# A change to a kernel

A Trainium2 kernel in raw Bass. Each change is traced through the code before it is run; then its result is given, and at the end why.

## The inputs

From the reference program:

~~~python
kernel_name = 'mk_adaln_d1_jaxref_r4_9f3fa3'
~~~

The reference program's inputs, by name, type and shape:

~~~text
L0_attn_x: float32 [1, 4096, 256]
L0_attn_mem: float32 [64, 256]
L0_attn_wq: float32 [256, 256]
L0_attn_wk: float32 [256, 256]
L0_attn_wv: float32 [256, 256]
L0_attn_wo: float32 [256, 256]
L0_attn_w1: float32 [1024, 256]
L0_attn_b1: float32 [1024]
L0_attn_w2: float32 [256, 1024]
L0_attn_b2: float32 [256]
L0_attn_lin1: float32 [256, 256]
L0_attn_lin2: float32 [256, 256]
L0_attn_alpha: float32 []
L0_attn_theta: float32 []
L0_ffn_wg: float32 [64, 256]
L0_ffn_shared_w1: float32 [1536, 256]
L0_ffn_shared_w2: float32 [256, 768]
L0_ffn_expert_w1: float32 [64, 1536, 256]
L0_ffn_expert_w2: float32 [64, 256, 768]
L0_c: float32 [1, 256]
L0_wmod: float32 [256, 1536]
~~~

## The kernel

This version passes the check below. Parts that the changes do not touch are left out, as marked.

~~~python
import math
from contextlib import ExitStack
import concourse.bass as bass
from concourse import mybir
F32 = mybir.dt.float32
F32R = mybir.dt.float32r
BF16 = mybir.dt.bfloat16
I32 = mybir.dt.int32
U32 = mybir.dt.uint32
ALU = mybir.AluOpType
ACT = mybir.ActivationFunctionType
AX = mybir.AxisListType.X
P = 128
D = 256
DC = D // P
HID = 1024
HC = HID // P
HEADS = 4
DH = D // HEADS
MEM = 64
TOKENS = 4096
TILES = TOKENS // P
CH = 512
TPC = CH // P
CHUNKS = TOKENS // CH
E = 64
TOPK = 8
HELD = 5
FFN = 768
FC = FFN // P
CAP = 160
CAP_B = CAP - P
QUAD = 4
RING = 8
REST = CAP - P
PIECE = 768
ROW = D + E + 1
NEG = -1e30
EPS = 1e-5
F32_EPS = 1.1920929e-07
HEAD_AT = [0, 2, 1, 3]
W2T_AT = [1, 2, 0, 7]
def wait_past(engine, sem, value):
    if isinstance(value, int) and value <= 0:
        return
    engine.wait_ge(sem, value)
def wait_apart(engine, sem, value, passed):
    engine.wait_ge(sem, value)
    engine.sem_inc(passed, 1)
def flat(a):
    names = "abcd"[:len(a.shape) - 1]
    return a.rearrange(f"p {' '.join(names)} -> p ({' '.join(names)})")
def mm_split(nc, out, w, x, first, last):
    pairs = ((w[0], x[0]), (w[0], x[1]), (w[1], x[0]))
    for i, (a, b) in enumerate(pairs):
        ins = nc.tensor.matmul(out, a, b, start=first and i == 0, stop=last and i == 2, skip_group_check=True)
    return ins
class Sems:
    def __init__(self, nc, prefix):
        self.nc, self.prefix, self.made = nc, prefix, {}
    def __call__(self, name):
        if name not in self.made:
            self.made[name] = self.nc.alloc_semaphore(self.prefix + name)
        return self.made[name]
    def clear(self, *others):
        self.nc.clear_and_free_semaphores([s for sems in (self, *others) for s in sems.made.values()])
        self.nc.all_engine_barrier()
RSQRT_STEPS = 3
RSQRT_OPS = 3 + 3 * RSQRT_STEPS
# ... lines 70 to 82 left out
LINE = 256
SHIFT = 192
UNIT = 32
ROW_BYTES = -(-ROW * 4 // UNIT) * UNIT
def to_line(nc, where, name, used):
    over = used % LINE
    if over:
        where.enter_context(nc.sbuf_tensor(name, [P, (LINE - over) // 4], F32))
def shared_buffers(nc, ctx, inner):
    def sb(where, name, shape, dt=F32):
        return where.enter_context(nc.sbuf_tensor(name, shape, dt))
# ... lines 94 to 106 left out
def first_xT(buf):
    return buf["early"][:, 3 * HID:4 * HID]
def cut(pair, *at):
    return tuple(t[at] for t in pair)
def memory_stage(nc, T, buf, psum, S):
    with ExitStack() as ctx:
        def sb(name, shape, dt=F32):
            return ctx.enter_context(nc.sbuf_tensor("a_" + name, shape, dt))
        def split(name, shape):
            return sb(name + "_high", shape, F32R), sb(name + "_low", shape, F32R)
# ... lines 117 to 169 left out
        with ExitStack() as at_first:
            raw = [at_first.enter_context(nc.sbuf_tensor(f"a_raw{i}", [P, HID], F32))[:] for i in range(8)]
# ... lines 172 to 175 left out
        MOD_BANK = (7, 0, 6)
# ... lines 177 to 180 left out
        def bank(b, n=CH):
            return psum[b][:, 0:n]
        def halves(w):
            a = w[:].rearrange("p a b -> p (a b)")
            return a[:, 0:HID], a[:, HID:2 * HID]
        def mm(out, lhsT, rhs, first, last):
            return nc.tensor.matmul(out, lhsT, rhs, start=first, stop=last, skip_group_check=True)
        LAST = TILES
        def tiles(eng, body):
            for n in range(4):
                body(n, n, n // 2)
            with eng.Fori(1, TILES // 4) as i:
                for q in range(4):
                    body(i * 4 + q, q, i * 2 + q // 2)
            body(LAST, 0, LAST // 2)
        slots = T["slots"].rearrange("(e r) d -> r e d", e=E)
        CLEARED = E // (TILES // 2)
        def known(n, least):
            return not isinstance(n, int) or n >= least
# ... lines 200 to 204 left out
            def load_chunk(c):
                sp.dma_start(x_pre[c], x_chunks[c]).then_inc(S(f"x_pre{c}"), 16)
# ... lines 207 to 231 left out
            def step(n, p):
                sp.wait_ge(S("xn"), n) if known(n, 1) else sp.wait_ge(S("xm"), 1)
                sp.dma_start(x_in[p][:], x_rows[bass.ds((n + 1) * P, P), :]).then_inc(S(f"x_in{p}"), 16)
                keep_xT(n)
                keep_swaT(n - 1)
            def keep_xT(n):
                if known(n, 1):
                    sp.wait_ge(S("xT"), n + 1)
                    sp.dma_start(T["xT"][bass.ds((n - 1) * P, P), :], flat(xT[:])).then_inc(S("xT_out"), 16)
            def keep_swaT(n):
                if known(n, 1):
                    sp.wait_ge(S("swaT"), n + 1)
                    sp.dma_start(T["swaT"][bass.ds((n - 1) * P, P), :], flat(swaT[:])).then_inc(S("swaT_out"), 16)
            def clear_slots(i):
                part = bass.ds(i * CLEARED, CLEARED)
                for half, rows in enumerate((P, CAP_B)):
                    sp.dma_start(slots[half * P:half * P + rows, part, :],
                                 fill[0:rows, half, :].unsqueeze(1).to_broadcast([rows, CLEARED, ROW]))\
                        .then_inc(S("slots_out"), 16)
# ... lines 251 to 319 left out
            def weight_low(i, name, raw, pair):
                pool.wait_ge(S("w_high"), i)
                pool.tensor_tensor(flat(pair[1][:]), flat(raw[:]), flat(pair[0][:]).bitcast(F32), ALU.subtract)\
                    .then_inc(S(name), 1)
            def sums(m):
                pool.wait_ge(S("dz"), 2 * m + 2)
                if m is LAST:
                    pool.wait_ge(S("dz_low"), 2 * LAST + 2)
                wait_past(pool, S("dz_sum"), m)
                pool.tensor_tensor(dz_sum[:], dz_sum[:], dz[:], ALU.add).then_inc(S("dz_sum"), 1)
# ... lines 330 to 367 left out
            def weight_high(name, raw, high):
                act.wait_ge(S(name), 16)
                act.copy(high, raw).then_inc(S("w_high"), 1)
            def turned(n):
                act.wait_ge(S("xT_mm"), n + 1)
                wait_past(act, S("qk_mm"), n)
                wait_past(act, S("xT_out"), (n - 1) * 16)
                act.copy(flat(xT[:]), bank(6, D)).then_inc(S("xT"), 1)
                wait_past(act, S("z_mm"), 2 * n)
                act.copy(flat(xTs[0][:]), bank(6, D)).then_inc(S("xT_high"), 1)
            def normalise(n, p, loads):
                act.wait_ge(S(f"x_in{p}"), loads * 16)
                m = n - 1
                act.activation(psum[6][:, D:2 * D], x_in[p][:], ACT.Identity, scale=rstd[:, bass.ds(m, 1)],
                               bias=offset[:, bass.ds(m, 1)]).then_inc(S("xn"), 1)
            def error_high(m, pm):
                act.wait_ge(S("e"), m + 1)
                wait_past(act, S("dW_mm"), 4 * m - 4 - 4 * pm)
                act.copy(es[pm][0][:], e[:]).then_inc(S("e_high"), 1)
                act.wait_ge(S("eT_mm"), m + 1)
                wait_past(act, S("dh_mm"), 2 * m)
                act.copy(flat(eT[0][:]), bank(2, D)).then_inc(S("eT_high"), 1)
                wait_past(act, S("swaT_out"), (m - 1) * 16)
                act.copy(flat(swaT[:]), psum[2][:, D:2 * D]).then_inc(S("swaT"), 1)
# ... lines 392 to 405 left out
            def kept(w):
                act.activation(flat(w[:]), flat(w[:]), ACT.Copy, scale=keep[:, 0:1]).then_inc(S("kept"), 1)
# ... lines 408 to 499 left out
        def _(dve):
            def weight_low(i, raw, pair):
                dve.wait_ge(S("w_high"), i)
                dve.tensor_tensor(pair[1], raw, pair[0].bitcast(F32), ALU.subtract).then_inc(S("w_low"), 1)
            def statistics(c):
                dve.wait_ge(S(f"x_pre{c}"), 16)
                for t in range(TPC):
                    ins = dve.bn_stats(stats[:, c * TPC + t, :], x_pre[c][:, t, :])
                ins.then_inc(S("stats"), 1)
                dve.wait_ge(S("stats"), c + 1)
                for t in range(c * TPC, (c + 1) * TPC):
                    ins = dve.bn_aggr(moments[:, t, :], stats[:, t, :])
                ins.then_inc(S("moments"), 1)
# ... lines 513 to 519 left out
            def modulation(j):
                dve.wait_ge(S("mod_mm"), j + 1)
                dve.tensor_copy(flat(mod[:, 2 * j:2 * j + 2, :]), bank(MOD_BANK[j])).then_inc(S("mod_copied"), 1)
            def deviations(call, chunks, part=range(RSQRT_OPS)):
                cols = slice(chunks[0] * TPC, (chunks[-1] + 1) * TPC)
                dve.wait_ge(S("moments"), chunks[-1] + 1)
                inverse_sqrt(dve, S("rstd"), call, rstd[:, cols], moments[:, cols, 1], half[:, cols], part)
                if part[-1] == RSQRT_OPS - 1:
                    dve.scalar_tensor_tensor(out=offset[:, cols], in0=moments[:, cols, 0], scalar=-1.0, in1=rstd[:, cols],
                                             op0=ALU.mult, op1=ALU.mult).then_inc(S("offset"), 1)
            def modulate(n):
                dve.wait_ge(S("xn"), n)
                xn = psum[6][:, D:2 * D]
                dve.tensor_tensor(xn, xn, mod[:, 1, :], ALU.mult).then_inc(S("xm_scaled"), 1)
                dve.wait_ge(S("xT_mm"), n)
                dve.wait_ge(S("xm_low"), n)
                dve.wait_ge(S("xm_scaled"), n)
                dve.tensor_tensor(xm[:], xn, mod[:, 0, :], ALU.add).then_inc(S("xm"), 1)
            def turned_low(n):
                dve.wait_ge(S("xT_high"), n + 1)
                wait_past(dve, S("z_mm"), 2 * n)
                dve.tensor_tensor(flat(xTs[1][:]), bank(6, D), flat(xTs[0][:]).bitcast(F32), ALU.subtract)\
                   .then_inc(S("xT_low"), 1)
            def error_low(m, pm):
                dve.wait_ge(S("e_high"), m + 1)
                dve.tensor_tensor(es[pm][1][:], e[:], es[pm][0][:].bitcast(F32), ALU.subtract)\
                   .then_inc(S("e_low"), 1)
                dve.wait_ge(S("eT_high"), m + 1)
                wait_past(dve, S("dh_mm"), 2 * m)
                dve.wait_ge(S("swaT"), m + 1)
                dve.tensor_tensor(flat(eT[1][:]), bank(2, D), flat(eT[0][:]).bitcast(F32), ALU.subtract)\
                   .then_inc(S("eT_low"), 1)
            def grad_z(m):
                dve.wait_ge(S("gp"), m + 1)
                wait_past(dve, S("dz_high"), 2 * m)
                wait_past(dve, S("dz_low"), 2 * m)
                wait_past(dve, S("dz_sum"), m)
                for g in range(2):
                    dve.wait_ge(S("dh_mm"), 2 * m + g + 1)
                    dve.tensor_tensor(dz[:, g * CH:(g + 1) * CH], bank((7, 0)[g]), gp[:, g * CH:(g + 1) * CH],
                                      ALU.mult).then_inc(S("dz"), 1)
            def grad_z_low(m, pm):
                for g in range(2):
                    dve.wait_ge(S("dz_high"), 2 * m + g + 1)
                    c = slice(g * CH, (g + 1) * CH)
                    dve.tensor_tensor(dzs[pm][1][:, c], dz[:, c], dzs[pm][0][:, c].bitcast(F32), ALU.subtract)\
                       .then_inc(S("dz_low"), 1)
            def gather_dW(b, into, banks, js=range(4)):
                for j in js:
                    part = into[:, j // 2, (j % 2) * CH:(j % 2 + 1) * CH]
                    dve.wait_ge(S("dW_mm"), 4 * b + j + 1)
                    wait_past(dve, S("dW"), 4 * b + j - 7)
                    dve.tensor_tensor(part, part, bank(banks[j]), ALU.add).then_inc(S("dW"), 1)
            def less_swa():
                return dve.scalar_tensor_tensor(out=e[:], in0=swa[:], scalar=theta[:, 0:1], in1=e[:],
                                                op0=ALU.mult, op1=ALU.add)
            def body(n, q, pairs):
# ... lines 577 to 591 left out
                for s in range(HEADS):
                    wait_past(dve, S("prob_exp"), n)
                    wait_apart(dve, S("s_mm"), n + 1, S("passed_dve"))
                    ins = dve.tensor_tensor_reduce(
                        out=logit[:, s, :], in0=psum[3 + s // 2][:, (s % 2) * D:(s % 2 + 1) * D], in1=masks[:, mask, :],
                        scale=float(DH) ** -0.5, scalar=-3e38, op0=ALU.add, op1=ALU.max, accum_out=peak[:, s:s + 1])
                    if s % 2:
                        ins.then_inc(S("peak"), 1)
# ... lines 600 to 694 left out
            def w1_low(j):
                k, part = j // 2, slice((j % 2) * CH, (j % 2 + 1) * CH)
                weight_low(7 + j, dW1T[:, k, part], (w1T[0][:, k, part], w1T[1][:, k, part]))
# ... lines 698 to 712 left out
            def modulations(js):
                pe.wait_ge(S("cond_w"), 1)
                for j in js:
                    pe.wait_ge(S(f"wmod_in{j}"), 16)
                    for k in range(DC):
                        ins = mm(bank(MOD_BANK[j]), cond_w[:, k, :], wmod[j][:, k, :], k == 0, k == DC - 1)
                    ins.then_inc(S("mod_mm"), 1)
            def turn(out, src):
                return nc.tensor.transpose(out, src, ident[:])
            def turn_x(n):
                pe.wait_ge(S("xm"), n + 1)
                wait_past(pe, S("zb"), 2 * n)
                for k in range(DC):
                    ins = turn(psum[6][:, k * P:(k + 1) * P], xm[:, k * P:(k + 1) * P])
                ins.then_inc(S("xT_mm"), 1)
            def turn_error(m):
                pe.wait_ge(S("e"), m + 1)
                pe.wait_ge(S("probT_hi"), m + 1)
                for k in range(DC):
                    turn(psum[2][:, k * P:(k + 1) * P], e[:, k * P:(k + 1) * P])
                for k in range(DC):
                    ins = turn(psum[2][:, D + k * P:D + (k + 1) * P], swa[:, k * P:(k + 1) * P])
                ins.then_inc(S("eT_mm"), 1)
            def backward(m):
                pe.wait_ge(S("eT_low"), m + 1)
                if not known(m, 1):
                    pe.wait_ge(S("w2n_low"), 1)
                for g in range(2):
                    for k in range(DC):
                        ins = mm_split(nc, bank((7, 0)[g]), cut(eT, slice(None), k, slice(None)),
                                       cut(w2n, slice(None), k, slice(g * CH, (g + 1) * CH)), k == 0, k == DC - 1)
                    ins.then_inc(S("dh_mm"), 1)
# ... lines 745 to 778 left out
            def values(n):
                wait_past(pe, S("probT_lo"), n)
                pe.wait_ge(S("xT_low"), n + 1)
                if not known(n, 1):
                    pe.wait_ge(S("w_low"), 3)
                for k in range(DC):
                    ins = mm_split(nc, bank(1, D), cut(xTs, slice(None), k, slice(None)),
                                   cut(wv, slice(None), k, slice(None)), k == 0, k == DC - 1)
                ins.then_inc(S("v_mm"), 1)
            def hidden_layer(n, g, ks):
                for k in ks:
                    ins = mm_split(nc, bank(5 + g), cut(xTs, slice(None), k, slice(None)),
                                   cut(w1T, slice(None), k, slice(g * CH, (g + 1) * CH)), k == 0, k == DC - 1)
                if ks[-1] == DC - 1:
                    ins.then_inc(S("z_mm"), 1)
# ... lines 794 to 886 left out
            def last_w1(at, t, first, last):
                for j in range(4):
                    ins = mm_split(nc, bank(3 + j),
                                   cut(xms[at], slice(None), slice((j // 2) * P, (j // 2 + 1) * P)),
                                   cut(dzs[t], slice(None), slice((j % 2) * CH, (j % 2 + 1) * CH)), first, last)
                    if last:
                        ins.then_inc(S("dW_mm"), 1)
                    yield j
                if not last:
                    ins.then_inc(S("dW1_even" if first else "dW1_odd"), 1)
            def turn_w2(groups):
                for g in groups:
                    for b in range(4):
                        j, k = 2 * g + b // 2, b % 2
                        nc.tensor.matmul(psum[W2T_AT[g]][:, b * P:(b + 1) * P], dW2[:, k, j * P:(j + 1) * P], ident[:],
                                         is_transpose=True, start=b == 0, stop=False, skip_group_check=True)
# ... lines 903 to 933 left out
def token_stage(nc, ctx, T, buf, psum, S):
    def sb(name, shape, dt=F32):
        return ctx.enter_context(nc.sbuf_tensor("b_" + name, shape, dt))
    def split(name, shape):
        return sb(name + "_high", shape, F32R), sb(name + "_low", shape, F32R)
# ... lines 939 to 947 left out
    before = sb("before", [P, P], BF16)
# ... lines 949 to 985 left out
    def bank(b, n=CH):
        return psum[b][:, 0:n]
    def mm(out, lhsT, rhs, first, last):
        return nc.tensor.matmul(out, lhsT, rhs, start=first, stop=last, skip_group_check=True)
    def wide(a, n):
        return a.unsqueeze(2).to_broadcast([P, TPC, n])
    def rows_of(a):
        return a.unsqueeze(1).to_broadcast([P, TPC, D])
    def block_of(a, k):
        return a[:, :, k * P:(k + 1) * P]
    def by_tile(a):
        return a.rearrange("p (t n) -> p t n", t=TPC)
# ... lines 998 to 1011 left out
    BANK_Z = range(8)
    AHEAD = 2
    LIN2_BANK, LIN2_FIRST = (7, 0), (7, 2)
    BANK_FIRST = [3, 4, 5, 6] + W2T_AT
    BANK_SH = [2, 3, 4, 5, 6, 7, 0, 1, 2, 3, 4, 5]
    BANK_LAST = [3, 4, 2, 1, 7, 0, 5, 6, 3, 4, 2, 1]
    BANK_END = [2, 3, 4, 5, 0, 1, 6, 7, 2, 3, 4, 5]
    LAST = CHUNKS - 1
    LIST = 16 * TPC * TOPK
    def sent(c, p):
        return (c - 2 + p) * (LIST // 2)
    def sync(sp, first_weights):
        def tiles(c):
            return bass.ds(c * TPC, TPC)
        def load_xT(c):
            wait_past(sp, S("xT_low"), c - 1)
            sp.dma_start(xT[:], xT_tiles[:, tiles(c), :]).then_inc(S("xT_in"), 16)
        def load_swaT(c):
            wait_past(sp, S("parts"), c)
            sp.dma_start(swaT[:], swaT_tiles[:, tiles(c), :]).then_inc(S("swaT_in"), 16)
        def load(c):
            wait_past(sp, S("x2"), c)
            sp.dma_start(x[:], x_rows[:, tiles(c), :]).then_inc(S("x_in"), 16)
        def store(c):
            sp.wait_ge(S("base"), 2 * c)
            sp.dma_start(out_rows[:, tiles(c - 1), :], base[:]).then_inc(S("base_out"), 16)
# ... lines 1038 to 1069 left out
        def tokens(c, row, p=None):
            if p is not None and (not isinstance(c, int) or c > 2):
                wait_apart(pool, S(f"row_out{p}"), sent(c, p), S("passed_pool"))
            pool.tensor_copy(row[:, :, D + E:ROW].bitcast(I32), token[:].unsqueeze(2)).then_inc(S("row_id"), 1)
            wait_apart(pool, S("row_id"), c, S("passed_pool"))
            pool.tensor_scalar(token[:], token[:], float(CH), None, ALU.add).then_inc(S("token"), 1)
            wait_apart(pool, S("token"), c, S("passed_pool"))
        def pace(c, k):
            at = (None, ("sh_mm", (c - 1) * 2 * FC + 9), ("sh_mm", c * 2 * FC), ("so_mm", 2 * c),
                  ("z_mm", (c + 1) * HC + 5), ("lin_mm", (c + 1) * 4 + 1), ("om_mm", (c + 1) * 2 + 1),
                  ("om_mm", (c + 1) * 2 + 2))[k]
            if at:
                wait_apart(pool, S(at[0]), at[1], S("passed_pool"))
        def scatter(c, row, index, ks, done, step=None):
            wait_apart(pool, S("weight"), c, S("passed_pool"))
            wait_apart(pool, S("row_x"), c, S("passed_pool"))
            wait_apart(pool, S("index"), c, S("passed_pool"))
            for k in ks:
                if step:
                    step(c, k)
                scatter_rows(pool, T, row, index, (k,), last_slot, done)
        last_slot = pool.to_reg(E * CAP - 1)
        pool.wait_ge(S("s1_low"), len(s1_raw))
        def routed_chunk(c, p, step):
            tokens(c, row[p], p)
            scatter(c, row[p], index[p], range(TOPK), lambda k: S(f"row_out{p}"), step)
# ... lines 1096 to 1100 left out
        def pace_last(c, k):
            at = (None, ("sh_mm", (c - 1) * 2 * FC + 5), ("sh_mm", (c - 1) * 2 * FC + 10), ("gate_mm", c + 1),
                  ("so_mm", 2 * c - 1))[k]
            if at:
                pool.wait_ge(S(at[0]), at[1])
# ... lines 1106 to 1113 left out
    def scalar(act):
        def turned_rows(c, banks):
            for g in range(2):
                act.wait_ge(S("hT_mm"), 2 * c - 1 + g)
                act.copy(hT[:, :, g * D:(g + 1) * D],
                         bank(banks[g]).rearrange("p (k t) -> p k t", k=DC)).then_inc(S("hT"), 1)
        def late(c):
            act.wait_ge(S("hT"), 2 * c)
            act.copy(flat(hTs[0][:]), flat(hT[:])).then_inc(S("hT_high"), 1)
            act.wait_ge(S("lg"), c)
            act.activation(gate[:], lg[:], ACT.Exp).then_inc(S("gate_exp"), 1)
        def copy_rows(c, hm, row, p):
            wait_past(act, S(f"row_out{p}"), sent(c, p))
            act.copy(row[:, :, 0:D], hm[:]).then_inc(S("row_x"), 1)
        def gT_high(c, j):
            act.wait_ge(S("gT"), (c - 1) * FC + j + 1)
            act.copy(gTs[0][:, j, :], gT[:, j, :]).then_inc(S("gT_high"), 1)
        def silu(c, banks, j):
            act.wait_ge(S("sh_mm"), (c - 1) * 2 * FC + 2 * j + 1)
            wait_past(act, S("gT"), (c - 1) * FC + max(j - 1, 0))
            act.activation(sil[j % 2], bank(banks[2 * j]), ACT.Silu).then_inc(S("sil"), 1)
        def late_shared(c, banks):
            for j in range(FC):
                silu(c, banks, j)
                if j > 0:
                    gT_high(c, j - 1)
            gT_high(c, FC - 1)
        def x_high(c):
            act.wait_ge(S("xT_in"), 16 * c)
            wait_past(act, S("z_mm"), c * HC)
            act.copy(xTs[0][:], xT[:]).then_inc(S("xT_high"), 1)
        def body(c, after, more, p=None):
# ... lines 1146 to 1201 left out
    def vector(dve):
        def clamps():
            dve.tensor_scalar(mod[:, 4, :], mod[:, 4, :], 1.0, None, ALU.add)
            clamp = hm
            for j, g in enumerate((2, 5)):
                dve.scalar_tensor_tensor(out=clamp[:, j, :], in0=mod[:, g, :], scalar=-1.0, in1=mod[:, g, :],
                                         op0=ALU.mult, op1=ALU.max).then_inc(S("clamped"), 1)
                dve.wait_ge(S("clamped"), 3 * j + 1)
                dve.tensor_scalar(clamp[:, j, :], clamp[:, j, :], 0.25, None, ALU.max)
                dve.tensor_scalar(mod[:, g, :], mod[:, g, :], 0.0, 2.0, ALU.is_ge, ALU.mult)\
                   .then_inc(S("clamped"), 1)
# ... lines 1213 to 1217 left out
        def low(out, raw, high):
            return dve.tensor_tensor(out, raw, high.bitcast(F32), ALU.subtract)
        def x_low(c):
            dve.wait_ge(S("xT_high"), c)
            low(xTs[1][:], xT[:], xTs[0][:]).then_inc(S("xT_low"), 1)
        def h2_low(c):
            for g in range(4):
                dve.wait_ge(S("h2_high"), c * HC + 2 * g + 2)
                part = slice(2 * g, 2 * g + 2)
                low(flat(h2[1][:, part, :]), flat(hidden[:, part, :]), flat(h2[0][:, part, :]))\
                    .then_inc(S("h2_low"), 1)
        def scores(c, at):
            lp = bank(at, TPC * E).rearrange("p (t e) -> p t e", t=TPC)
            dve.wait_ge(S("gate_mm"), c)
            dve.tensor_reduce(lmax[:], lp, AX, ALU.max).then_inc(S("lmax"), 1)
            dve.wait_ge(S("lmax"), c)
            dve.tensor_tensor(lg[:], lp, wide(lmax[:], E), ALU.subtract).then_inc(S("lg"), 1)
        def hT_low(c):
            dve.wait_ge(S("hT_high"), c)
            low(flat(hTs[1][:]), flat(hT[:]), flat(hTs[0][:])).then_inc(S("hT_low"), 1)
        def route(c, row, p=None):
# ... lines 1239 to 1245 left out
            for t in range(TPC):
                ins = dve.max(top[:, t, :], gate[:, t, :])
            ins.then_inc(S("top"), 1)
            wait_apart(dve, S("top"), c, S("passed_dve"))
# ... lines 1250 to 1253 left out
            dve.wait_ge(S("rest"), c)
            dve.tensor_scalar(wsum[:], wsum[:], F32_EPS, None, ALU.max)
            dve.tensor_scalar(chosen_b[:], rest[:], 0.0, None, ALU.is_lt)
            dve.tensor_scalar(chosen[:], rest[:], 0.0, None, ALU.is_lt).then_inc(S("chosen"), 1)
            dve.wait_ge(S("chosen"), c)
            dve.reciprocal(wrec[:], wsum[:]).then_inc(S("wrec"), 1)
            dve.wait_ge(S("wrec"), c)
            if p is not None:
                wait_past(dve, S(f"row_out{p}"), sent(c, p))
            dve.tensor_tensor(row[:, :, D:D + E], gate[:], wide(wrec[:], E), ALU.mult).then_inc(S("weight"), 1)
        def slots_of(c, index, p=None):
            dve.wait_ge(S("rank_mm"), c)
            for t in range(TPC):
                wait_past(dve, S("carry"), (c - 1) * TPC + t)
                dve.tensor_tensor(rank[:, t, :], psum[1][:, D + t * E:D + (t + 1) * E], carry[:], ALU.add)\
                   .then_inc(S("rank"), 1)
                dve.wait_ge(S("rank"), (c - 1) * TPC + t + 1)
                dve.tensor_tensor(carry[:], carry[:], psum[1][:, t * E:(t + 1) * E], ALU.add)\
                   .then_inc(S("carry"), 1)
            dve.scalar_tensor_tensor(out=fits[:], in0=rank[:], scalar=float(CAP), in1=chosen[:],
                                     op0=ALU.is_lt, op1=ALU.mult)
            dve.tensor_tensor(slot[:], slot_base[:].unsqueeze(1).to_broadcast([P, TPC, E]), rank[:], ALU.subtract)\
               .then_inc(S("fits"), 1)
            dve.wait_ge(S("fits"), c)
            dve.tensor_tensor(slot[:], slot[:], fits[:], ALU.mult).then_inc(S("slot"), 1)
            wait_apart(dve, S("slot"), c, S("passed_dve"))
            for t in range(TPC):
                ins = dve.max(slot8[:, t, :], slot[:, t, :])
            ins.then_inc(S("slot8"), 1)
            dve.wait_ge(S("slot8"), c)
            if p is not None:
                wait_past(dve, S(f"row_out{p}"), sent(c, p))
            dve.tensor_scalar(index[:], slot8[:], -1.0, float(E * CAP), ALU.mult, ALU.add).then_inc(S("index"), 1)
        def merge(c):
            dve.wait_ge(S("gated"), 4 * c + 2)
            dve.tensor_tensor(g1[:], g1[:], swaT[:], ALU.mult)
            dve.wait_ge(S("gated"), 4 * c + 4)
            dve.tensor_tensor(g2[:], g2[:], om[:], ALU.mult).then_inc(S("parts"), 1)
            dve.wait_ge(S("parts"), c + 1)
            dve.tensor_tensor(g1[:], g1[:], g2[:], ALU.add).then_inc(S("merged"), 1)
        def gT_low(c, j):
            dve.wait_ge(S("gT_high"), (c - 1) * FC + j + 1)
            low(gTs[1][:, j, :], gT[:, j, :], gTs[0][:, j, :]).then_inc(S("gT_low"), 1)
        def gated(c, banks, j):
            dve.wait_ge(S("sil"), (c - 1) * FC + j + 1)
            dve.wait_ge(S("sh_mm"), (c - 1) * 2 * FC + 2 * j + 2)
            wait_past(dve, S("so_mm"), (c - 1) * 2)
            dve.tensor_tensor(gT[:, j, :], bank(banks[2 * j + 1]), sil[j % 2], ALU.mult).then_inc(S("gT"), 1)
        def shared(c, banks):
            for j in range(FC):
                gated(c, banks, j)
                if j > 0:
                    gT_low(c, j - 1)
            gT_low(c, FC - 1)
        def base_rows(c, merges, x2, base=base):
            dve.wait_ge(S("merged"), merges)
            for g in range(2):
                dve.wait_ge(S("so_mm"), 2 * c - 1 + g)
                if not isinstance(c, int) or c < CHUNKS:
                    wait_past(dve, S("base_out"), (c - 1) * 16)
                dve.tensor_tensor(base[:, 2 * g:2 * g + 2, :], bank(6 + g).rearrange("p (t d) -> p t d", t=2),
                                  mod[:, 5, :].unsqueeze(1).to_broadcast([P, 2, D]), ALU.mult)\
                   .then_inc(S("base_raw"), 1)
                dve.wait_ge(S("base_raw"), 2 * c - 1 + g)
                dve.tensor_tensor(base[:, 2 * g:2 * g + 2, :], base[:, 2 * g:2 * g + 2, :],
                                  x2[:, 2 * g:2 * g + 2, :], ALU.add).then_inc(S("base"), 1)
        def residual(c, x2, hm, last):
            dve.wait_ge(S("x_in"), 16 * (c + 1))
            for g in range(2):
                dve.wait_ge(S("mT_mm"), 2 * c + g + 1)
                if g == 0 and not last:
                    wait_past(dve, S("base"), 2 * c)
                dve.tensor_tensor(x2[:, 2 * g:2 * g + 2, :], bank((5 if last else 2) + g).rearrange("p (t d) -> p t d", t=2),
                                  mod[:, 2, :].unsqueeze(1).to_broadcast([P, 2, D]), ALU.mult)\
                   .then_inc(S("x2_raw"), 1)
            dve.wait_ge(S("x2_raw"), 2 * c + 2)
            dve.tensor_tensor(x2[:], x2[:], x[:], ALU.add).then_inc(S("x2"), 1)
            dve.wait_ge(S("x2"), c + 1)
            for t in range(TPC):
                ins = dve.bn_stats(stats[:, t, :], x2[:, t, :])
            ins.then_inc(S("stats"), 1)
            wait_apart(dve, S("stats"), c + 1, S("passed_dve"))
            for t in range(TPC):
                ins = dve.bn_aggr(moments[:, t, :], stats[:, t, :])
            ins.then_inc(S("moments"), 1)
            dve.wait_ge(S("moments"), c + 1)
            inverse_sqrt(dve, S("rstd"), c, rstd[:], moments[:, :, 1], half[:])
            if not last:
                wait_past(dve, S("hT_mm"), 2 * c)
                wait_past(dve, S("row_x"), c)
            for t in range(TPC):
                ins = dve.tensor_scalar(hm[:, t, :], x2[:, t, :], moments[:, t, 0:1], rstd[:, t:t + 1],
                                        ALU.subtract, ALU.mult)
            ins.then_inc(S("hn"), 1)
            dve.wait_ge(S("hn"), c + 1)
            dve.tensor_tensor(hm[:], hm[:], rows_of(mod[:, 4, :]), ALU.mult).then_inc(S("hscaled"), 1)
            dve.wait_ge(S("hscaled"), c + 1)
            dve.tensor_tensor(hm[:], hm[:], rows_of(mod[:, 3, :]), ALU.add).then_inc(S("hm"), 1)
        def body(c, after, more, p=None):
            h2_low(c)
            if after:
                scores(c, 2)
                hT_low(c)
                route(c, row[p], p)
            else:
                for i, (cols, raw) in enumerate(s1_raw):
                    dve.wait_ge(S("s1_high"), i + 1)
                    low(s1_flat[1][:, cols], raw, s1_flat[0][:, cols]).then_inc(S("s1_low"), 1)
                x_low(c + 1)
            for m in range(DC):
                dve.wait_ge(S("om_mm"), 2 * c + m + 1)
                wait_past(dve, S("parts"), c)
                dve.tensor_scalar(block_of(om, m), by_tile(bank(3 + m)), b2c[:, m:m + 1], None, ALU.add)\
                   .then_inc(S("om"), 1)
            if after:
                slots_of(c, index[p], p)
            if after and more:
                shared(c, BANK_SH)
            merge(c)
            if not after:
                dve.wait_ge(S("s2_high"), 1)
                low(flat(s2T[1][:]), s2_raw, flat(s2T[0][:])).then_inc(S("s2_low"), 1)
            if more:
                if after:
                    x_low(c + 1)
                    base_rows(c, c + 1, x2)
                residual(c, x2, hm, False)
            else:
                for j in (0, 1):
                    gated(c, BANK_LAST, j)
                residual(c, x2_last, hm_last, True)
        for g in range(4):
            low(flat(w2T[1][:, 2 * g:2 * g + 2, :]), bank(W2T_AT[g]), flat(w2T[0][:, 2 * g:2 * g + 2, :]))\
                .then_inc(S("w2T_low"), 1)
        clamps()
        body(0, False, True)
        body(1, True, True, 1)
        body(2, True, True, 0)
        with dve.Fori(3, LAST, 2) as c:
            body(c, True, True, 1)
            body(c + 1, True, True, 0)
        body(LAST, True, False, 1)
        for j in (2, 3, 4):
            gated(LAST, BANK_LAST, j)
            gT_low(LAST, j - 2)
        gT_low(LAST, 3)
        scores(CHUNKS, 5)
        gated(LAST, BANK_LAST, 5)
        gT_low(LAST, 4)
        hT_low(CHUNKS)
        gT_low(LAST, 5)
        route(CHUNKS, buf["last_row"])
        slots_of(CHUNKS, buf["last_index"])
        base_rows(CHUNKS - 1, CHUNKS, x2)
        shared(CHUNKS, BANK_END)
        base_rows(CHUNKS, CHUNKS, x2_last, last_base(buf))
    def tensor(pe):
        def turn(out, src):
            return nc.tensor.transpose(out, src, ident[:])
        def turn_rows(c, hm, banks=(0, 1)):
            pe.wait_ge(S("hm"), c)
            for g in range(2):
                for b in range(4):
                    k, t = b // 2, 2 * g + b % 2
                    ins = turn(psum[banks[g]][:, b * P:(b + 1) * P], hm[:, t, k * P:(k + 1) * P])
                ins.then_inc(S("hT_mm"), 1)
        def gates(c, at=2):
            pe.wait_ge(S("hT"), 2 * c)
            for t in range(TPC):
                for k in range(DC):
                    ins = mm(psum[at][:, t * E:(t + 1) * E], hT[:, k, t * P:(t + 1) * P], wgT[:, k, :],
                             k == 0, k == DC - 1)
            ins.then_inc(S("gate_mm"), 1)
        def ranks(c):
            pe.wait_ge(S("chosen"), c)
            flat = chosen_b[:].rearrange("p t e -> p (t e)")
            mm(psum[1][:, 0:TPC * E], every[:], flat, True, True)
            mm(psum[1][:, D:D + TPC * E], before[:], flat, True, True).then_inc(S("rank_mm"), 1)
        def shared_up(c, banks, step, blocks=range(2 * FC)):
            for i in blocks:
                j, part = i // 2, i % 2
                step(i)
                if i >= 8:
                    pe.wait_ge(S("gT"), (c - 1) * FC + (i - 8) // 2 + 1)
                col = (FC + j if part == 0 else j) * P
                for k in range(DC):
                    ins = mm_split(nc, bank(banks[i]), cut(s1T, slice(None), k, slice(col, col + P)),
                                   cut(hTs, slice(None), k, slice(None)), k == 0, k == DC - 1)
                ins.then_inc(S("sh_mm"), 1)
        def shared_down(c, order=((0, 0, range(FC)), (0, 1, range(FC)), (1, 0, range(FC)), (1, 1, range(FC)))):
            seen = -1
            for g, t, ks in order:
                for k in ks:
                    if k > seen:
                        pe.wait_ge(S("gT_low"), (c - 1) * FC + max(k, 2) + 1)
                        seen = k
                    ins = mm_split(nc, psum[6 + g][:, t * D:(t + 1) * D],
                                   cut(gTs, slice(None), k, slice((2 * g + t) * P, (2 * g + t + 1) * P)),
                                   cut(s2T, slice(None), k, slice(None)), k == 0, k == FC - 1)
                if t == 1:
                    ins.then_inc(S("so_mm"), 1)
        def routed(c):
            pe.wait_ge(S("lg"), c)
            pe.wait_ge(S("hT_low"), c)
        def amid(c, i):
            if i == 0:
                routed(c)
            if i == 1:
                pe.wait_ge(S("om"), 2 * c + 2)
            if i in (3, 4, 5, 6):
                pe.wait_ge(S("gated"), 4 * c + i - 2)
            if i == 7:
                pe.wait_ge(S("carry"), c * TPC)
        def before_merge(c, i):
            if i == 0:
                routed(c)
                pe.wait_ge(S("om"), 2 * c + 2)
            if i == 3:
                pe.wait_ge(S("carry"), c * TPC)
        def after_merge(c, i):
            if i in (4, 5):
                pe.wait_ge(S("gated"), 4 * c + i - 1)
            if i in (6, 7):
                pe.wait_ge(S("x2_raw"), 2 * c + i - 5)
        def at_end(c, i):
            if i == 0:
                routed(c)
            if i == 1:
                ranks(c)
            if i == 5:
                pe.wait_ge(S("carry"), c * TPC)
            if i == 6:
                pe.wait_ge(S("base_raw"), 2 * c - 2)
        def gate_of_attention(c, m):
            for k in range(DC):
                ins = mm(bank(5 + m), linT[:, 0, k, m * P:(m + 1) * P], block_of(swaT, k), k == 0, k == DC - 1)
            ins.then_inc(S("lin_mm"), 1)
        def hidden_layer(c, after, js):
            if after:
                pe.wait_ge(S("xT_low"), c)
            for j in js:
                if not after and j >= 4:
                    pe.wait_ge(S("w2T_low"), j - 3)
                if j in (2, 3):
                    wait_past(pe, S("x2_raw"), 2 * c - 3 + j)
                if j == 6 and after:
                    wait_past(pe, S("base_raw"), 2 * c - 2)
                for k in range(DC):
                    ins = mm_split(nc, bank((BANK_Z if after else BANK_FIRST)[j]), cut(w1T, slice(None), k, slice(j * P, (j + 1) * P)),
                                   [block_of(a, k) for a in xTs], k == 0, k == DC - 1)
                ins.then_inc(S("z_mm"), 1)
        def body(c, after, last=False, begun=0):
            hidden_layer(c, after, range(begun, HC))
            if not after:
                pe.wait_ge(S("lin_in"), 16)
            pe.wait_ge(S("swaT_in"), 16 * (c + 1))
            pe.wait_ge(S("h2"), c * HC + 6)
            gate_of_attention(c, 0)
            if after:
                turn_rows(c, hm)
            pe.wait_ge(S("h2"), c * HC + 7)
            gate_of_attention(c, 1)
            if after:
                gates(c)
            pe.wait_ge(S("h2"), c * HC + 5)
            for m in range(DC):
                for k in range(HC):
                    if m == 0 and k % 2 == 0:
                        pe.wait_ge(S("h2_low"), c * 4 + k // 2 + 1)
                    ins = mm_split(nc, bank(3 + m), cut(w2T, slice(None), k, slice(m * P, (m + 1) * P)),
                                   cut(h2, slice(None), k, slice(None)), k == 0, k == HC - 1)
                ins.then_inc(S("om_mm"), 1)
            if after:
                ranks(c)
            for k in range(DC):
                pe.wait_ge(S("om"), 2 * c + k + 1)
                for m in range(DC):
                    ins = mm(bank((LIN2_BANK if after else LIN2_FIRST)[m]), linT[:, 1, k, m * P:(m + 1) * P], block_of(om, k), k == 0, k == DC - 1)
                    if k == DC - 1:
                        ins.then_inc(S("lin_mm"), 1)
            if after and not last:
                shared_up(c, BANK_SH, lambda i: amid(c, i))
                shared_down(c)
            if last:
                shared_up(c, BANK_LAST, lambda i: before_merge(c, i), range(4))
            if not after:
                hidden_layer(1, True, range(AHEAD))
            pe.wait_ge(S("merged"), c + 1)
            for g in range(2):
                for b in range(4):
                    t, k = 2 * g + b // 2, b % 2
                    ins = turn(psum[(5 if last else 2) + g][:, b * P:(b + 1) * P], g1[:, t, k * P:(k + 1) * P])
                ins.then_inc(S("mT_mm"), 1)
            if last:
                shared_up(c, BANK_LAST, lambda i: after_merge(c, i), range(4, 2 * FC))
        body(0, False)
        pe.wait_ge(S("wg_in"), 16)
        pe.wait_ge(S("s1_low"), len(s1_raw))
        pe.wait_ge(S("s2_low"), 1)
        body(1, True, begun=AHEAD)
        with pe.Fori(2, CHUNKS - 1) as c:
            body(c, True)
        body(LAST, True, last=True)
        pe.wait_ge(S("gT"), (LAST - 1) * FC + 3)
        turn_rows(CHUNKS, hm_last, (7, 0))
        pe.wait_ge(S("gT"), (LAST - 1) * FC + 4)
        gates(CHUNKS, 5)
        shared_down(LAST, ((0, 0, range(4)), (1, 0, range(4)), (0, 0, range(4, FC)), (1, 0, range(4, FC)),
                           (0, 1, range(FC)), (1, 1, range(FC))))
        shared_up(CHUNKS, BANK_END, lambda i: at_end(CHUNKS, i))
        shared_down(CHUNKS)
    return (sync, gpsimd, scalar, vector, tensor), (row[1], index[1])
def last_base(buf):
    return buf["early"][:, DC * 2 * FFN:DC * 2 * FFN + TPC * D].rearrange("p (t d) -> p t d", t=TPC)
def slot_rows(T, n, at, rows):
    return T["slots"][bass.ds(n * CAP + at, rows), :]
def scatter_rows(pool, T, row, index, ks, last_slot, done):
    for k in ks:
        for t in range(TPC):
            pool.indirect_dma_start(
                out=T["slots"], out_offset=bass.IndirectOffsetOnAxis(ap=index[:, t, k:k + 1], axis=0),
                in_=row[:, t, :], in_offset=None, bounds_check=last_slot, oob_is_err=False).then_inc(done(k), 16)
def expert_stage(nc, ctx, T, buf, held, psum, S, B):
    def sb(name, shape, dt=F32):
        return ctx.enter_context(nc.sbuf_tensor("c_" + name, shape, dt))
    def split(name, shape):
        return sb(name + "_high", shape, F32R), sb(name + "_low", shape, F32R)
    mod, ident = buf["mod"], buf["ident"]
    w1 = [sb(f"w1_{p}", [P, DC, 2 * FFN]) for p in range(2)]
    w2_first = sb("w2_0", [P, FC, D])
    xT_first = sb("xT0", [P, DC, CAP])
    x = [sb(f"x{q}", [P, ROW]) for q in range(RING)]
    x_rest = [sb(f"x_rest{p}", [P, ROW]) for p in range(2)]
    to_line(nc, ctx, "c_line", (2 + RING) * ROW_BYTES + xT_first.shape[1] * CAP * 4)
    xT = [xT_first, sb("xT1", [P, DC, CAP])]
    early = [buf["early"][:, p * FC * D:(p + 1) * FC * D].rearrange("p (k d) -> p k d", k=FC) for p in range(2)]
    w2 = [w2_first[:]] + early + [sb(f"w2_{q}", [P, FC, D])[:] for q in range(3, RING)]
    to_line(nc, ctx, "c_shift", LINE - SHIFT)
    w2s = [split(f"w2s{p}", [P, FC, D]) for p in range(2)]
    to_line(nc, ctx, "c_shift_2", SHIFT)
    sil = sb("sil", [P, FC, CAP])
    gT = [sb(f"gT{q}", [P, FC, CAP]) for q in range(RING)]
    gTs = [split(f"gTs{p}", [P, FC, P]) for p in range(2)]
    y = [sb(f"y{q}", [P, D]) for q in range(RING)]
    y_rest = [sb(f"y_rest{p}", [P, D]) for p in range(2)]
    token_rest = [sb(f"token_rest{q}", [REST, 2]) for q in range(RING)]
    row, index = held
    H = FC // 2
    Y_BANK = (5, 7)
    Y_REST_BANK = 6
    QUADS = E // QUAD
    def quarter(j):
        return slice(j * REST, (j + 1) * REST)
    def mm(out, lhsT, rhs, first, last):
        return nc.tensor.matmul(out, lhsT, rhs, start=first, stop=last, skip_group_check=True)
    def experts(eng, step):
        for n in range(RING):
            step(n, n, 0)
        with eng.Fori(1, E // RING - 1) as i:
            for q in range(RING):
                step(i * RING + q, q, i)
        for n in range(E - RING, E):
            step(n, n % RING, E // RING - 1)
    def quad_of(q, i):
        return i * (RING // QUAD) + q // QUAD
    def groups_of(n):
        return min(n // QUAD, QUADS - 1) + 1 + (n >= E - 2)
    def in_pieces(tile):
        return tile.rearrange("p k n -> p (k n)").rearrange("p (c f) -> p c f", f=PIECE)
    def load_w1(sp, n, p):
        sp.dma_start(in_pieces(w1[p][:]), T["e1T"][bass.ds(n, 1)].rearrange("a c p f -> p (a c) f"))\
          .then_inc(S(f"w1_in{p}"), 16)
    def load_w2(sp, n, q):
        sp.dma_start(in_pieces(w2[q]), T["e2T"][bass.ds(n, 1)].rearrange("a c p f -> p (a c) f"))\
          .then_inc(S(f"w2_in{q}"), 16)
    def first_weights(sp):
        sp.wait_ge(B("lin_mm"), 4 * CHUNKS)
        for n in range(2):
            load_w1(sp, n, n)
        load_w2(sp, 0, 0)
    def sync(sp):
        def load_rest(n, q):
            sp.dma_start(x_rest[q // QUAD][quarter(q % QUAD), :], slot_rows(T, n, P, REST))\
              .then_inc(S(f"rest_in{q}"), 16)
        def step(n, q, i):
            first = isinstance(n, int) and n < RING
            if first:
                sp.wait_ge(B(f"level{n}"), 16 * TPC)
                if n >= HELD:
                    sp.wait_ge(B(f"held{n}"), 16 * TPC)
                load_rest(n, q)
            elif q % QUAD == 0:
                sp.wait_ge(S("y_rest"), quad_of(q, i) - 1)
                for j in range(QUAD):
                    load_rest(n + j, q + j)
            wait_past(sp, S("added"), (n - RING + 1) * 32)
            sp.dma_start(x[q][:], slot_rows(T, n, 0, P)).then_inc(S(f"x_in{q}"), 16)
            sp.dma_start(token_rest[q][:], slot_rows(T, n, P, REST)[:, D + E - 1:ROW]).then_inc(S(f"token_in{q}"), 16)
            if not first or n >= 2:
                sp.wait_ge(S("h_mm"), (n - 1) * 4)
                load_w1(sp, n, q % 2)
            if not first or n >= 1:
                if not first:
                    wait_past(sp, S("rest_mm"), quad_of(q, i) - 1)
                load_w2(sp, n, q)
            if isinstance(n, int) and n == 1:
                sp.wait_ge(B("base"), 2 * CHUNKS)
                out_rows = T["out"][0:TOKENS, :].rearrange("(c t p) d -> p (c t) d", p=P, t=TPC)
                sp.dma_start(out_rows[:, TOKENS // P - TPC:TOKENS // P, :], last_base(buf)).then_inc(S("base_out"), 16)
        of_all = 16 * TPC * TOPK * (CHUNKS // 2 - 1)
        sp.wait_ge(B("row_out0"), of_all)
        sp.wait_ge(B("row_out1"), of_all + 16 * TPC * HELD)
        sp.wait_ge(B("gT_low"), CHUNKS * FC)
        experts(sp, step)
        sp.wait_ge(S("added"), E * 32)
    def scalar(act):
        def silu(n, g):
            act.wait_ge(S("h_mm"), 4 * n + 2 * g + 1)
            wait_past(act, S("gT"), 2 * n - 1 + g)
            act.activation(flat(sil[:, g * H:(g + 1) * H, :]), psum[1 + 2 * g][:, 0:H * CAP], ACT.Silu)\
               .then_inc(S("sil"), 1)
        def g_high(n, q, g):
            act.wait_ge(S("gT"), 2 * n + g + 1)
            wait_past(act, S("y_mm"), n - 1)
            act.copy(gTs[q % 2][0][:, g * H:(g + 1) * H, :], gT[q][:, g * H:(g + 1) * H, 0:P]).then_inc(S("g_high"), 1)
        def step(n, q, i):
            p = q % 2
            act.wait_ge(S("xT_mm"), n + 1)
            wait_past(act, S("h_mm"), (n - 1) * 4)
            by_block = psum[0][:, 0:2 * DC * P].rearrange("p (s k t) -> p s k t", s=2, k=DC)
            act.copy(xT[p][:, :, 0:P], by_block[:, 0])
            act.copy(xT[p][:, :, P:CAP], by_block[:, 1, :, quarter(q % QUAD)]).then_inc(S("xT"), 1)
            if not isinstance(n, int) or n >= 1:
                silu(n - 1, 1)
                g_high(n - 1, (q - 1) % RING, 1)
            silu(n, 0)
            act.wait_ge(S(f"w2_in{q}"), (i + 1) * 16)
            wait_past(act, S("y_mm"), n - 1)
            act.copy(flat(w2s[p][0][:]), flat(w2[q])).then_inc(S("w2_high"), 1)
            g_high(n, q, 0)
        experts(act, step)
        silu(E - 1, 1)
        g_high(E - 1, RING - 1, 1)
    def vector(dve):
        def low(out, raw, high):
            return dve.tensor_tensor(out, raw, high.bitcast(F32), ALU.subtract)
        def product(n, q, i, g):
            dve.wait_ge(S("sil"), 2 * n + g + 1)
            dve.wait_ge(S("h_mm"), 4 * n + 2 * g + 2)
            if g == 0 and (not isinstance(n, int) or n >= RING):
                dve.wait_ge(S("rest_mm"), quad_of(q, i) - 1)
            dve.tensor_tensor(flat(gT[q][:, g * H:(g + 1) * H, :]), psum[2 + 2 * g][:, 0:H * CAP],
                              flat(sil[:, g * H:(g + 1) * H, :]), ALU.mult).then_inc(S("gT"), 1)
        def g_low(n, q, g):
            part = slice(g * H, (g + 1) * H)
            dve.wait_ge(S("g_high"), 2 * n + g + 1)
            low(gTs[q % 2][1][:, part, :], gT[q][:, part, 0:P], gTs[q % 2][0][:, part, :]).then_inc(S("g_low"), 1)
        def y_rows(n, q):
            dve.wait_ge(S("y_mm"), n + 1)
            dve.scalar_tensor_tensor(out=y[q][:], in0=psum[Y_BANK[q % 2]][:, 0:D],
                                     scalar=x[q][:, bass.ds(D + n, 1)], in1=mod[:, 5, :],
                                     op0=ALU.mult, op1=ALU.mult).then_inc(S("y"), 1)
        def rest_rows(n, p, group, js):
            dve.wait_ge(S("rest_mm"), group + 1)
            for j in js:
                ins = dve.scalar_tensor_tensor(out=y_rest[p][quarter(j), :], in0=psum[Y_REST_BANK][quarter(j), 0:D],
                                               scalar=x_rest[p][quarter(j), bass.ds(D + n + j, 1)],
                                               in1=mod[quarter(j), 5, :], op0=ALU.mult, op1=ALU.mult)
            ins.then_inc(S("y_rest"), 1)
        def step(n, q, i):
            static = isinstance(n, int)
            if not static or n >= 2:
                y_rows(n - 2, (q - 2) % RING)
# ... lines 1727 to 1746 left out
        def add(rows, token):
            pool.indirect_dma_start(
                out=T["out"], out_offset=bass.IndirectOffsetOnAxis(ap=token, axis=0),
                in_=rows, in_offset=None, bounds_check=last_row, oob_is_err=True,
                compute_op=ALU.add).then_inc(S("added"), 16)
# ... lines 1752 to 1764 left out
        def level(k, at, count):
            wait_apart(pool, S(at), count, S("passed_pool"))
            scatter_rows(pool, T, buf["last_row"], buf["last_index"], (k,), last_slot, lambda k: B(f"level{k}"))
        def held_level(k, at, count):
            wait_apart(pool, S(at), count, S("passed_pool"))
            scatter_rows(pool, T, row, index, (k,), last_slot, lambda k: B(f"held{k}"))
# ... lines 1771 to 1802 left out
        def up(n, p, g):
            for part in range(2):
                wait_past(pe, S("sil" if part == 0 else "gT"), 2 * n - 1 + g)
                for j in range(H):
                    col = ((FC if part == 0 else 0) + g * H + j) * P
                    for k in range(DC):
                        ins = mm(psum[1 + 2 * g + part][:, j * CAP:(j + 1) * CAP], w1[p][:, k, col:col + P],
                                 xT[p][:, k, :], k == 0, k == DC - 1)
                ins.then_inc(S("h_mm"), 1)
        def down(n, p):
            pe.wait_ge(S("w2_low"), n + 1)
            wait_past(pe, S("y"), n - 1)
            for k in range(FC):
                if k % H == 0:
                    pe.wait_ge(S("g_low"), 2 * n + k // H + 1)
                ins = mm_split(nc, psum[Y_BANK[p]][:, 0:D], cut(gTs[p], slice(None), k, slice(None)),
                               cut(w2s[p], slice(None), k, slice(None)), k == 0, k == FC - 1)
            ins.then_inc(S("y_mm"), 1)
        def down_rest(p, group, js):
            wait_past(pe, S("y_rest"), group)
            for k in range(FC):
                for j in js:
                    q = p * QUAD + j
                    ins = mm(psum[Y_REST_BANK][quarter(j), 0:D], gT[q][:, k, P:CAP], w2[q][:, k, :],
                             k == 0, k == FC - 1)
            ins.then_inc(S("rest_mm"), 1)
# ... lines 1829 to 1851 left out
def build(nc, T):
    with ExitStack() as ctx:
        psum = [ctx.enter_context(nc.psum_tensor(f"bank{b}", [P, CH], F32)) for b in range(8)]
# ... lines 1855 to 1866 left out
                def _(sp):
                    by_token[0](sp, by_expert[5])
                    by_expert[0](sp)
                @block.gpsimd
                def _(pool):
                    by_token[1](pool)
                    by_expert[1](pool)
                @block.scalar
                def _(act):
                    by_token[2](act)
                    by_expert[2](act)
                @block.vector
                def _(dve):
                    by_token[3](dve)
                    by_expert[3](dve)
                @block.tensor
                def _(pe):
                    by_token[4](pe)
                    by_expert[4](pe)
            tokens.clear(experts)
def kernel(**inputs):
# ... lines 1888 to 1891 left out
    def split(w):
        k, n = w.shape
        return np.ascontiguousarray(w.reshape(k // P, P, n).transpose(1, 0, 2))
    def pieces(w):
        return np.ascontiguousarray(w.reshape(E, P, -1, PIECE).transpose(0, 2, 1, 3))
# ... lines 1897 to 1923 left out
    T = {k: nc.dram_tensor("in_" + k, v.shape, mybir.dt.from_np(v.dtype), kind="ExternalInput").ap()
         for k, v in arrays.items()}
    T["out"] = nc.dram_tensor("out_rows", (TOKENS + CAP, D), F32, kind="ExternalOutput").ap()
    T["xT"] = nc.dram_tensor("xT_tiles", (TOKENS, D), F32, kind="Internal").ap()
    T["swaT"] = nc.dram_tensor("swaT_tiles", (TOKENS, D), F32, kind="Internal").ap()
    T["slots"] = nc.dram_tensor("slots", (E * CAP, ROW), F32, kind="Internal").ap()
# ... lines 1930 to 1933 left out
~~~

## The check

Each version is built for the chip and then run in the instruction-level simulator with its race detector on. The run must end, and the outputs must be finite and agree with the reference within bounds. A version can fail by a data race, a semaphore race, a deadlock, NaN or inf, wrong values, a read of memory that it has not written, or a refusal by the build. The simulator fills memory that was never written with NaN and refuses most reads of bytes that still belong to an earlier tile.

## Change 1, to the kernel above

~~~diff
--- before.py
+++ after.py
@@ -1445,7 +1445,7 @@
             for g, t, ks in order:
                 for k in ks:
                     if k > seen:
-                        pe.wait_ge(S("gT_low"), (c - 1) * FC + max(k, 2) + 1)
+                        pe.wait_ge(S("gT_low"), (c - 1) * FC + k + 1)
                         seen = k
                     ins = mm_split(nc, psum[6 + g][:, t * D:(t + 1) * D],
                                    cut(gTs, slice(None), k, slice((2 * g + t) * P, (2 * g + t + 1) * P)),
@@ -1533,7 +1533,8 @@
                         ins.then_inc(S("lin_mm"), 1)
             if after and not last:
                 shared_up(c, BANK_SH, lambda i: amid(c, i))
-                shared_down(c)
+                shared_down(c, ((0, 0, range(3)), (1, 0, range(3)), (0, 0, range(3, FC)), (1, 0, range(3, FC)),
+                                (0, 1, range(FC)), (1, 1, range(FC))))
             if last:
                 shared_up(c, BANK_LAST, lambda i: before_merge(c, i), range(4))
             if not after:
~~~

### Trace

1. The hunks.
 - Hunk 1, `shared_down`: the wait on `gT_low` before a block k changes from `max(k, 2) + 1` to `k + 1`. It touches semaphore `gT_low`, PSUM banks 6 and 7, and operands `gTs` and `s2T`. It applies to all callers.
 - Hunk 2, `body` in `tensor`: the middle chunks pass an explicit order (g, t, ks) in six segments, with the t=0 halves of banks 6 and 7 cut at k=3.

2. Hunk 2, accumulation groups. `start` is `k == 0`, and `mm_split` applies it only to its first product. Bank 6 columns 0:256 receive k=0..2, then bank 7 columns 0:256 receive k=0..2, then each gets k=3..5. Does any `start` fall inside an open group of the same bank? The t=1 starts clear the has_written bits of their whole bank (the Trainium skill, "PSUM — Partial Sum Buffer"), but they come after both t=0 halves have taken k=5. Each of the four sums covers k=0..5 once. The groups stay intact.

3. Hunk 2, counts. `if t == 1: ins.then_inc(S("so_mm"), 1)` fires for (0,1) and (1,1) only. Two increments per chunk remain, with bank 6 finished at the first and bank 7 at the second, since each t=0 half precedes both. `base_rows` waits for `2 * c - 1 + g`, which is 1 and 2 for c=1. This matches.

4. Hunk 1, operand readiness. `gT_low(c, j)` brings the count to `(c - 1) * FC + j + 1`. For c=1 the new waits are 1, 2, 3, 4, 5, 6 for k=0..5. Every block of `gTs[1]` is counted before its k is used. `gT_low` waits for `gT_high` of the same j, so `gTs[0]` is ready too. `seen` makes each wait happen once, and the second segment repeats blocks already covered. No operand is read early.

5. Hunk 1, bank ownership. What did banks 6 and 7 hold before `shared_down` writes them? `BANK_SH = [2, 3, 4, 5, 6, 7, 0, 1, 2, 3, 4, 5]`, so i=4 writes bank 6 (gate part of j=2) and i=5 writes bank 7 (up part of j=2). The readers are `silu`, `act.activation(sil[j % 2], bank(banks[2 * j]), ACT.Silu)` with j=2 on bank 6, and `gated`, which reads `bank(banks[2 * j + 1])` with j=2, on bank 7.

6. Which PE waits cover those reads, for c=1? In `shared_up`, `if i >= 8` waits for `gT` at 1, 1, 2, 2 for i=8..11. That reaches `gated` of j=1 only. The waits of `amid` concern `lg`, `hT_low`, `om`, `gated` and `carry`; none follows the reads of j=2. Next comes k=0 with `gT_low` >= 1.

7. What does `gT_low` >= 1 imply? DVE `shared` runs: gated 0, gated 1, gT_low 0, gated 2, gT_low 1, gated 3, gT_low 2. So gT_low 0 precedes gated 2. ACT `late_shared` runs: silu 0, silu 1, gT_high 0, silu 2, gT_high 1. gT_high 0, which gT_low 0 needs, precedes silu 2. Neither read of j=2 is behind the value 1. The old value 3 required gT_low 2, which sits after gated 2; gated 2 waits for `sil` at 3, so both reads were covered.

8. Could another path order the first write? PE's first write is `psum[6][:, 0:256]`, k=0, start set. silu 2 needs only `sh_mm` at 5 and `gT` at 1, and nothing makes PE wait for `sil` 3 or `gT` 3. ACT's `body` is partly left out, but PE's waits are printed in full. The k=1 wait (value 2) is behind gT_high 1 and gated 2, yet it comes after k=0 has written bank 6. Bank 7 escapes: its first write follows the k=1 and k=2 waits in the new order. The open pair is PE's write of bank 6 against silu 2's read, in the same bank and quadrants.

9. Middle and last trips. At c=4 the wait is 19, while the j=2 read belongs to count 21: same gap. For `shared_down(LAST, ...)`, `BANK_LAST` puts bank 7 at i=4 and bank 6 at i=7; PE waits for `gT` at +3 and +4 first, so it is covered. For `shared_down(CHUNKS)`, `BANK_END` puts bank 6 at i=6 and bank 7 at i=7 (j=3). `gT_low` 1 is before silu 3 and gated 3, so bank 6 is exposed again; the old value 3 was behind gated 3.

10. Weighing. There is no cyclic wait, since every new wait is lower than before. Operands, counts and accumulation flags hold. The missing order of bank 6 is present on every schedule and first met at c=1; whether values also go wrong depends on timing, because i=10 and i=11 give ACT some slack. The forecast is a data race on PSUM bank 6 between the k=0 matmul of `shared_down` and the Silu read of j=2.

Verdict before the run: it fails with a data race (chance of passing: 5 in 100).

### Result

The version failed with a data race.

~~~text
PsumBankConflict: PSUM bank conflict (core 0): PE WRITE(bank6) and the earlier Activation READ(bank6) both use PSUM bank 6, partitions 0-31, and nothing orders them: the earlier instruction is Activation instruction #864 and engine PE is only synchronized with Activation instructions through #863.
Prior Instruction I-5210 : ACT Activation wait:S[b_gT]>=1 out=[dt.float32@early_set+3072:[[4096, 128], [1, 512]]] in=[dt.float32@bank6_set:[[512, 128], [1, 512]], 0, 1, 0] func=ActivationFunctionType.Silu  update:S[b_sil]++1
Current Instruction I-8711 :  PE Matmult wait:S[b_gT_low]>=1 out=[dt.float32@bank6_set:[[512, 128], [1, 256]]] in=[dt.float32r@b_s2T_high_set:[[1536, 128], [1, 256]], dt.float32r@b_h2_high_set:[[4096, 128], [1, 128]]] start_tensor_calc=True stop_tensor_calc=False tile_size=(128, 128) tile_position=(0, 0) 
~~~

## Trying a fix

Steps 8 and 9 found this: PE I-8711 waits only for `b_gT_low` >= 1 while Silu I-5210 still reads bank 6. A repair can supply `gT` at `(c - 1) * FC + 4`, covering j=2 in middle chunks and j=3 in `shared_down(CHUNKS)`.

~~~diff
--- before.py
+++ after.py
@@ -1443,4 +1443,5 @@
         def shared_down(c, order=((0, 0, range(FC)), (0, 1, range(FC)), (1, 0, range(FC)), (1, 1, range(FC)))):
             seen = -1
+            pe.wait_ge(S("gT"), (c - 1) * FC + 4)
             for g, t, ks in order:
                 for k in ks:
~~~

`gated` of j=3 comes after `gated` of j=2 on DVE, and each follows its Silu through `sil`, so the count frees banks 6 and 7 for every caller. The products of j=3 need only `sh_mm` up to 8, already issued by PE, so no cycle arises; the old `gT_low` value 3 implied the same count. The finer operand waits and new order remain. The main residual risk is a fault hidden behind the first. Chance of passing: 92 in 100.

The patched version passed the check.

The run confirms that the added `gT` wait closes the reported fault; the patched version was not run on a chip. It cures the fault but holds more than middle chunks need: `(c - 1) * FC + 3` covers j=2. There +4 already implies a `gT_low` count of `(c - 1) * FC + 2`, so the waits for k=0 and k=1 no longer hold PE. "Still reads" is too strong: the message shows only missing order. No run tested `shared_down(CHUNKS)` alone. For `shared_down(LAST, ...)` the `gT` count alone does not free bank 7: `turn_rows(CHUNKS, hm_last, (7, 0))` writes that bank again, and the wait for `hT` in `gates` orders that use; the ACT caller that reads it is left out.

## Why change 1 failed

The rule is the Trainium skill's, in "PSUM — Partial Sum Buffer": a TensorE write and a ScalarE read in one bank and quadrant at once raise `PSUM_COLLISION` and spoil data. Before the change, `max(k, 2) + 1` asked for gT_low 2, which in `shared` DVE issues after gated 3, so both Silu reads lay behind it. A chip would be harmed if the two accesses overlap; i=10 and i=11 give some slack.

The trace in hindsight. The forecast was right. Steps 5 to 8 decided it: they named bank 6, the j=2 Silu and the `gT_low` value 1. Step 10 is false where it says "every new wait is lower than before": the old waits for k=0..5 at c=1 are 3, 3, 3, 4, 5, 6 and the new ones 1, 2, 3, 4, 5, 6, so only k=0 and k=1 drop. No wait rises, and no wait inside `shared_down` needs an `so_mm` increment of its own chunk, the first of which the new order moves later, so its deadlock conclusion stands.

The second exposure in step 9, bank 6 in `shared_down(CHUNKS)`, was not run by itself and rests partly on the left-out caller in `scalar`; the patched version covers it, since its `gT` wait reaches gated 3. The patched version's pass supports steps 2 to 4: the new order, its counts and the lower operand waits stay in it, though where DVE runs `shared` the added wait already implies those for k=0 and k=1.

To carry over. When a semaphore wait is lowered to what the operands need, check whether the old value also proved that another engine had finished with the PSUM bank about to be overwritten; walk both engines' issue orders up to the new value.
